# A change to a kernel

A Trainium2 kernel in raw Bass. Each change is traced through the code before it is run; then its result is given, and at the end why.

## The inputs

From the reference program:

~~~python
kernel_name = 'mk_prb_d4_jaxref_r4_5b6fe6'
~~~

The reference program's inputs, by name, type and shape:

~~~text
L0_attn_x: float32 [8, 512, 256]
L0_attn_Wq: float32 [256, 256]
L0_attn_bq: float32 [256]
L0_attn_Wk: float32 [256, 256]
L0_attn_bk: float32 [256]
L0_attn_Wv: float32 [256, 256]
L0_attn_bv: float32 [256]
L0_attn_Wo: float32 [256, 256]
L0_attn_bo: float32 [256]
L0_attn_J_attn: float32 [16, 16, 16]
L0_attn_lambda_attn: float32 []
L0_ffn_W1: float32 [1024, 256]
L0_ffn_b1: float32 [1024]
L0_ffn_W2: float32 [256, 1024]
L0_ffn_b2: float32 [256]
L0_ffn_scale: float32 []
L1_attn_Wq: float32 [256, 256]
L1_attn_Wk: float32 [256, 64]
L1_attn_Wv: float32 [256, 64]
L1_attn_Wo: float32 [256, 256]
L1_ffn_slot_init: float32 [64, 256]
L1_ffn_slot_scale: float32 [64, 1]
L1_ffn_w1: float32 [128, 512]
L1_ffn_b1: float32 [128]
L1_ffn_w2: float32 [64, 128]
L1_ffn_b2: float32 [64]
L1_ffn_gru_wih: float32 [768, 256]
L1_ffn_gru_whh: float32 [768, 256]
L1_ffn_gru_bih: float32 [768]
L1_ffn_gru_bhh: float32 [768]
L1_ffn_wv: float32 [256, 256]
L1_ffn_bv: float32 [256]
L1_ffn_wo: float32 [256, 256]
L1_ffn_bo: float32 [256]
L1_ffn_tau: float32 [1]
L2_attn_W_in: float32 [256, 1024]
L2_attn_conv_w: float32 [512, 1, 4]
L2_attn_W_x: float32 [512, 32]
L2_attn_W_dt: float32 [16, 512]
L2_attn_b_dt: float32 [512]
L2_attn_W_Bp: float32 [16, 512]
L2_attn_D_param: float32 [512]
L2_attn_W_out: float32 [512, 256]
L2_ffn_Wg: float32 [256, 8]
L2_ffn_W1: float32 [8, 256, 352]
L2_ffn_W2: float32 [8, 256, 352]
L2_ffn_W3: float32 [8, 352, 256]
L2_ffn_Ws1: float32 [256, 704]
L2_ffn_Ws2: float32 [256, 704]
L2_ffn_Ws3: float32 [704, 256]
L3_attn_Wq: float32 [256, 256]
L3_attn_Wk: float32 [256, 256]
L3_attn_Wv: float32 [256, 256]
L3_attn_Wo: float32 [256, 256]
L3_ffn_ln_gamma: float32 [256]
L3_ffn_ln_beta: float32 [256]
L3_ffn_fc1_q: int32 [256, 1024]
L3_ffn_fc1_scales: float32 [2, 1024]
L3_ffn_fc1_bias: float32 [1024]
L3_ffn_fc2_q: int32 [1024, 256]
L3_ffn_fc2_scales: float32 [8, 256]
L3_ffn_fc2_bias: float32 [256]
~~~

## The kernel

This version passes the check below. Parts that the changes do not touch are left out, as marked.

~~~python
from contextlib import ExitStack
import concourse.bass as bass
from concourse import mybir
F32 = mybir.dt.float32
BF16 = mybir.dt.bfloat16
F32R = mybir.dt.float32r
I32 = mybir.dt.int32
U32 = mybir.dt.uint32
ACT = mybir.ActivationFunctionType
ALU = mybir.AluOpType
AX = mybir.AxisListType.X
P = 128
# ... lines 13 to 16 left out
GROUPS, GH = 4, 4
# ... lines 18 to 44 left out
    def __init__(self, sem, per, start=1):
        self.sem, self.per, self.start = sem, per, start
    def at(self, l, it, k=0):
# ... lines 48 to 59 left out
        return self.full.at(l, it, sum(r is not None for _, r in self.plan[l][:self.order[l][name] + 1]))
# ... lines 61 to 69 left out
        for earlier in ([self.plan[l - 1]] if l else []) + ([self.plan[l]] if ROUNDS[l] > 1 else []):
# ... lines 71 to 78 left out
    def __init__(self, eng, sem, per, start=1):
        self.eng, self.sig, self.count = eng, Signal(sem, per, start), 0
    def begin(self, l, it):
        self.l, self.it, self.count = l, it, 0
# ... lines 83 to 88 left out
    def wait(self, k=None):
# ... lines 90 to 165 left out
def build(nc, d, out):
    ctx = ExitStack()
    with ctx:
# ... lines 169 to 172 left out
        def sem(name):
            return ctx.enter_context(nc.semaphore(name))
# ... lines 175 to 178 left out
        m_dram = dram("m_dram", [GROUPS, 8, SEQ])
        rows_dram = dram("rows_dram", [8, DIM])
        xg = dram("xg", [SPARE + (10 + EXPERTS) * P, DIM])
        yg_dram = dram("yg_dram", [2 * PAIRS * P, DIM])
        xl = sb("xl", [P, TT, DIM])
        xn = sb("xn", [P, TT, DIM + 4])
        whole_xnT = ExitStack()
        xnT = sb("xnT", [P, KT, SEQ], F32, whole_xnT)
        whole_xnT.close()
        xnT_low = sb("xnT_low", [P, KT, SEQ])
        xres = sb("xres", [P, TT, DIM])
        bias_bc = sb("bias_bc", [P, 2, DIM])
        ident = sb("ident", [P, P])
        ident_bf = sb("ident_bf", [P, P], BF16)
        stats = sb("stats", [P, TT, 6])
        mv = sb("mv", [P, TT, 2])
        veps = sb("veps", [P, TT])
        rstd = sb("rstd", [P, TT])
        mhalf = sb("mhalf", [P, TT])
        yidx = sb("yidx", [P, BATCH + 1, 8], I32)
        ycur = sb("ycur", [P, 8], I32)
        wrec = sb("wrec", [P, BATCH, 8])
        wcur = sb("wcur", [P, 8])
        hsT = sb("hsT", [P, KT, 64])
        ghb = sb("ghb", [P, 6, 64])
        attn = ExitStack()
        vext = sb("vext", [P, TT, NH, 32], F32, attn)
        vbias = sb("vbias", [P, DIM], F32, attn)
        heads = sb("heads", [P, TT, DIM], F32, attn)
        oc = sb("oc", [P, KT, SEQ], F32, attn)
        uraw = sb("uraw", [P, 2, SEQ], F32, attn)
        rt = sb("rt", [P, 2, TT, GH], F32, attn)
        nmax = sb("nmax", [P, 2, TT, GH], F32, attn)
        msplit = sb("msplit", [P, 2, TT, 2, GH], F32, attn)
        mrow = sb("mrow", [8, 2, SEQ], F32, attn)
        parts = sb("parts", [P, 2, 2, SEQ], F32, attn)
        full = ExitStack()
        probs = sb("probs", [P, 2, GH * SEQ], F32, full)
        banks = [ps(f"bank{i}") for i in range(2)]
        pairs = [ps(f"pair{i}", 1024) for i in range(2)]
        bank_u = ps("bank_u")
        bank_m = ps("bank_m")
        sc = Ring(sem, "sc", banks + [bank_m], plans(sc_plan0, sc_plan1, NOTHING, sc_plan3))
        st = Ring(sem, "st", pairs, plans(st_plan0, st_plan1, ST_PLAN2, st_plan3))
        pu = Ring(sem, "pu", [bank_u], plans(pu_plan1, pu_plan1, NOTHING, pu_plan1))
        s2 = Ring(sem, "s2", [bank_u, bank_m] + banks, plans(lambda front, back: [], lambda front, back: [], S2_PLAN, lambda front, back: []))
        def done(ring, l, it, name):
            p, u = ring.plan[l], ring.order[l][name]
            return ring.free[p[u][1]].at(l, it, sum(x == p[u][1] for _, x in p[:u + 1]))
        opened = {by: [] for by in ("sync", "gpsimd", "scalar", "vector", "tensor")}
        opened["tensor"] += [sc.full, st.full, pu.full, s2.full]
        for ring in (sc, st, pu, s2):
            opened["scalar"].append(ring.free["act"])
            opened["vector"].append(ring.free["dve"])
        def sig(name, per, by):
            signal = Signal(sem(name), spread(per))
            opened[by].append(signal)
            return signal
        def open_signals(eng, by):
            for signal in opened[by]:
                eng.sem_inc(signal.sem, 1)
        def normalised(n):
            return spread([n, n, {MAIN2: n}, {MAIN3: n}, {COMB: n}])
        x_loaded = Signal(sem("x_loaded"), normalised(16), 16)
        ln_moments = Signal(sem("ln_moments"), normalised(TT), TT)
        ln_rstd = Signal(sem("ln_rstd"), normalised(1), 1)
        xn_ready = Signal(sem("xn_ready"), normalised(TT), TT)
        xres_loaded = sig("xres_loaded", [16, 16, 16, 0], "sync")
        xres_ready = sig("xres_ready", [1, 1, 0, 1], "gpsimd")
        y_stored = sig("y_stored", [16] * LAYERS, "sync")
        split = sig("split", NSPLIT, "vector")
        parts_stored = [sig(f"parts_stored{i}", [(16 * SLOT0.count(i), 0), (16 * (i < 3), 0), 0, (16, 0)], "sync") for i in range(4)]
        stack_loaded = [sig(f"stack_loaded{g}", [(64, 0), (128, 0), 0, (128, 0)], "sync") for g in range(GROUPS)]
        kn_high = sig("kn_high", [(2, 0), 0, 0, 0], "vector")
        high_ready = sig("high_ready", [(6, 0), (3, 0), 0, (4, 0)], "scalar")
        m_ready = sig("m_ready", [(2, 2), (2, 2), 0, (2, 2)], "vector")
        m_stored = sig("m_stored", [(16, 48), (16, 48), 0, (16, 48)], "sync")
        m_loaded = [sig(f"m_loaded{i}", [(16 - 16 * i, 16 + 16 * i), (32 - 32 * i, 32 + 32 * i), 0, (32 - 32 * i, 32 + 32 * i)], "sync")
                    for i in range(2)]
        pv_done = sig("pv_done", [16, 16, 0, 4], "tensor")
# ... lines 259 to 264 stand in the diff
        fences = sem("fences")
        def maxima_order(l):
            return [2, 3] * BACK[l] + [0, 1] * FRONT[l]
        def maxima_ready(l, it, g):
            return m_ready.at(l, it, 0 if g == 1 else maxima_order(l).index(g) + 1)
        def max_rows_loaded(l, it, g):
            return m_loaded[g % 2].at(l, it, (2 if LAYER[l] in (1, 3) else 1) * (16 * (g // 2 + 1) if g % 2 else 8 * g))
        def score_at(l, i):
            return (2 * (i // (2 * TT)) + i % 2, i // 2 % TT) if LAYER[l] == 1 else (i // TT, i % TT)
        def stack_ready(l, it, g):
            return stack_loaded[g].at(l, it, 0 if g > (2 if LAYER[l] == 1 else 1) else stack_loaded[g].per[l])
        first_heads = sig("first_heads", [{PRE0: 64}, 0, 0, {PRE3: 128}], "sync")
        xl_kept = sig("xl_kept", [0, 0, 0, 1], "gpsimd")
        indices_ready = sig("indices_ready", [0, 0, 0, {PRE3: 1, MAIN3: 1}, {COMB: 1}], "gpsimd")
        rows_gathered = [Signal(sem(f"rows_gathered{t}"), spread([0, 0, 0, {PRE3: 32, MAIN3: 32}, {COMB: 32}]), 0) for t in range(TT)]
        def fence(eng):
            eng.sem_inc(fences, 1)
        block = ctx.enter_context(nc.Block())
        x_tok = d["x"].rearrange("b (t p) f -> b p t f", p=P)
        xs_tok = xs[:, :, :].rearrange("b (t p) f -> b p t f", p=P)
        out_tok = out.rearrange("b (t p) f -> b p t f", p=P)
        l0 = ExitStack()
        q_a = sb("q_a", [P, GROUPS, GH, SEQ], F32, l0)
        k_a = sb("k_a", [P, GROUPS, GH, SEQ], F32, l0)
        hid0 = sb("hid0", [P, 8, SEQ], F32, l0)
        kn32 = sb("kn32", [P, KT, SEQ], F32, l0)
        tq = sb("tq", [P, KT, SEQ], F32, l0)
        whole_w0 = ExitStack()
        wq0 = sb("wq0", [P, KT, DIM], F32, whole_w0)
        wk0 = sb("wk0", [P, KT, DIM], F32, whole_w0)
        wv0 = sb("wv0", [P, KT, DIM], F32, whole_w0)
        whole_w0.close()
        w0_low = sb("w0_low", [P, 3, KT, DIM], F32, l0)
        wo0 = sb("wo0", [P, KT, DIM], F32, l0)
        bq0 = sb("bq0", [P, KT], F32, l0)
        bk0 = sb("bk0", [P, KT], F32, l0)
        bq_4 = sb("bq_4", [P, KT], F32, l0)
        b10 = sb("b10", [P, 8], F32, l0)
        j_rows = sb("j_rows", [P, KT, HD], F32, l0)
        same_head = sb("same_head", [P, NH], F32, l0)
        lam = sb("lam", [P, 1], F32, l0)
        jbd = sb("jbd", [P, KT, HD, NH], F32, l0)
        w1_high = sb("w1_high", [P, KT, 1024], F32, l0)
        xnT_high0 = sb("xnT_high0", [P, KT, SEQ], F32, l0)
        w0_high = sb("w0_high", [P, 3, KT, DIM], F32, l0)
        whole_w1 = ExitStack()
        w1e = sb("w1e", [P, KT, 1024], F32, whole_w1)
        whole_w1.close()
        w1_low = sb("w1_low", [P, KT, 1024], F32, l0)
        w2e = sb("w2e", [P, 8, DIM], F32, l0)
        even_rows = sb("even_rows", [P, 4, DIM], F32, l0)
        odd_cols = sb("odd_cols", [P, KT, 8], F32, l0)
        lscale = sb("lscale", [P, 1], F32, l0)
        l0.close()
        rows_stored = sig("rows_stored", [(16, 0), 0, 0, 0], "sync")
        rows_loaded = [sig(f"rows_loaded{i}", [(16, 0), 0, 0, 0], "sync") for i in range(2)]
        w1_ready = sig("w1_ready", [(1, 0), 0, 0, 0], "vector")
        w2_ready = sig("w2_ready", [(0, 1), 0, 0, 0], "vector")
        w1_split = sig("w1_split", [(2, 0), 0, 0, 0], "gpsimd")
        turned_high = sig("turned_high", [(1, 0), 0, 0, 0], "scalar")
        w1_loaded = sig("w1_loaded", [{MAIN0: 16}, 0, 0, 0], "sync")
        w2_loaded = sig("w2_loaded", [{MAIN0: 16}, 0, 0, 0], "sync")
        def ln_stats(dve, l, it, step, k):
            dve.wait_ge(*(x_loaded.at(l, it, 16) if k else (x_loaded.sem, 16)))
            for t in range(TT):
                step.mark(nc.vector.bn_stats(stats[:, t, :], xl[:, t, :]))
            step.wait()
            fence(dve)
            for t in range(TT):
                nc.vector.bn_aggr(mv[:, t, :], stats[:, t, :]).then_inc(ln_moments.sem, 1)
        def ln_rsqrt(pool, l, it, step, k):
            pool.wait_ge(*(ln_moments.at(l, it, TT) if k else (ln_moments.sem, TT)))
            fence(pool)
            step.mark(nc.gpsimd.tensor_scalar(veps[:], mv[:, :, 1], EPS, None, ALU.add))
            step.wait()
            nc.gpsimd.tensor_tensor(rstd[:], veps[:], mhalf[:], ALU.pow).then_inc(ln_rstd.sem, 1)
        def ln_normalise(dve, l, it, k):
            dve.wait_ge(*(ln_rstd.at(l, it, 1) if k else (ln_rstd.sem, 1)))
            for t in range(TT):
                nc.vector.tensor_scalar(xn[:, t, 0:DIM], xl[:, t, :], mv[:, t, 0:1], rstd[:, t:t + 1],
# ... lines 345 to 354 left out
        def pe_project(pe, l, it, name, weight, m, width=P, rhs=None, offset=0, ring=sc):
# ... lines 356 to 409 left out
        def pe_weigh_values(pe, l, it, g, kt, kv=lambda g, h: GH * g + h):
            for hp in range(2):
                pe.wait_ge(*done(st, l, it, ("E", g, kt, hp)))
            if kt == 0:
                if g == 0:
                    pe.wait_ge(*done(st, l, it, "V"))
                for s in pu.vacated(l, it, ("U", g)):
                    pe.wait_ge(*s)
            for h in range(GH):
                ins = nc.tensor.matmul(bank_u[32 * h:32 * h + 32, :], vext[:, kt, kv(g, h), :],
                                       probs[:, kt % 2, h * SEQ:(h + 1) * SEQ], start=(kt == 0), stop=(kt == TT - 1))
            ins.then_inc(pv_done.sem, 1)
        def split0(i):
            slot = SLOT0[i]
            if slot < 2:
                return parts[:, slot, :, :]
            return oc[:, :, :] if slot == 2 else heads[:, :, :].rearrange("p (a t) f -> p a (t f)", a=2)
        def raw0(l, i):
            if i > 5:
                return kn32[:, i - 6, :]
            return st.tile(l, "JJ" if i > 3 else f"QK{i // 2}")[:, i % 2 * SEQ:(i % 2 + 1) * SEQ]
        def pe0(pe, l, it):
            front, back = FRONT[l], BACK[l]
            def q(g, h):
                return q_a[0:96, g, h, :]
            def k(g, h):
                return k_a[0:96, g, h, :]
            def pair(g, h):
                return k_a[0:98, g, h, :], q_a[0:98, g, h, :]
            def maxima(g, first, last):
                if back if g > 1 else front:
                    for i in range(first, last):
                        pe_scores(pe, l, it, g, i, q, k)
            def claim(name):
                for s in st.vacated(l, it, name):
                    pe.wait_ge(*s)
            def project(name, half, high, low, m, before_low=lambda: None):
                for n, (weight, turned) in enumerate(((high, xnT_high0), (low, xnT_high0), (high, xnT_low))):
                    if n == 2:
                        before_low()
                    for k_ in range(KT):
                        ins = nc.tensor.matmul(st.tile(l, name)[:, half * SEQ:(half + 1) * SEQ],
                                               weight[:, k_, m * P:(m + 1) * P].bitcast(F32R), turned[:, k_, :].bitcast(F32R),
                                               start=(n == 0 and k_ == 0), stop=(n == 2 and k_ == KT - 1))
                if half:
                    ins.then_inc(st.full.sem, 1)
            def values():
                claim("V")
                for t in range(TT):
                    at = slice(t * P, (t + 1) * P)
                    for n, (turned, weight) in enumerate(((xnT_high0, w0_high), (xnT_high0, w0_low), (xnT_low, w0_high))):
                        for k_ in range(KT):
                            ins = nc.tensor.matmul(st.tile(l, "V")[:, t * DIM:(t + 1) * DIM], turned[:, k_, at].bitcast(F32R),
                                                   weight[:, 2, k_, :].bitcast(F32R),
                                                   start=(n == 0 and k_ == 0), stop=(n == 2 and k_ == KT - 1))
                ins.then_inc(st.full.sem, 1)
            def turned_parts():
                pe.wait_ge(*done(st, l, it, "T"))
            if back:
                values()
                pe_max_rows(pe, l, it, 1)
                pe.wait_ge(*w1_split.at(l, it))
                fence(pe)
                for i in range(8):
                    if i % 2 == 0:
                        claim(("HH", i // 2))
                    project(("HH", i // 2), i % 2, w1_high, w1_low, i)
                    maxima(2, 2 * i, 2 * i + 2)
                maxima(3, 0, 2)
                for kt in range(TT - 1):
                    pe_scores_t(pe, l, it, 0, kt, pair, lambda: None)
                    if kt == 0:
                        pe_max_rows(pe, l, it, 2)
                        maxima(3, 2, 4)
                    if kt:
                        pe_weigh_values(pe, l, it, 0, kt - 1)
                maxima(3, 4, 6)
            if front:
                pe_transpose_xn(pe, l, it)
            if back:
                pe_weigh_values(pe, l, it, 0, TT - 2)
                pe_scores_t(pe, l, it, 0, TT - 1, pair, lambda: maxima(3, 6, 8))
# ... lines 492 to 498 stand in the diff
            if front:
                project("QK0", 1, w0_high[:, 0, :, :], w0_low[:, 0, :, :], 1)
            maxima(3, 10, 12)
            if front:
                claim("QK1")
                project("QK1", 0, w0_high[:, 1, :, :], w0_low[:, 1, :, :], 0)
            maxima(3, 12, 14)
            if front:
# ... lines 507 to 512 stand in the diff
                if front:
                    for k_ in range(KT):
                        ins = nc.tensor.matmul(st.tile(l, "JJ")[:, m * SEQ:(m + 1) * SEQ],
                                               jbd[:, k_, 8 * m:8 * m + 8, :].rearrange("p e h -> p (e h)"),
                                               tq[:, k_, :], start=(k_ == 0), stop=(k_ == KT - 1))
                    if m:
                        ins.then_inc(st.full.sem, 1)
            maxima(3, 14, 16)
            if back:
                pe_weigh_values(pe, l, it, 0, TT - 1)
                for kt in range(TT):
                    pe_scores_t(pe, l, it, 1, kt, pair, lambda: None)
                    if kt == 2:
                        pe_max_rows(pe, l, it, 3)
                    if kt:
                        pe_weigh_values(pe, l, it, 1, kt - 1)
                    if kt == 2:
                        pe_turn_sums(pe, l, it, 0)
                if not front:
                    pe_slots(pe, l)
            for kt in range(TT):
                if back:
                    pe_scores_t(pe, l, it, 2, kt, pair, lambda: maxima(0, max(0, 4 * kt - 4), max(0, 4 * kt - 2)))
                    pe_weigh_values(pe, l, it, 2 if kt else 1, (kt - 1) % TT)
                else:
                    maxima(0, max(0, 4 * kt - 4), max(0, 4 * kt - 2))
                maxima(0, max(0, 4 * kt - 2), 4 * kt)
                if back and kt == 1:
                    pe_turn_sums(pe, l, it, 1)
            if back and not front:
                pe_slot_gates(pe, l)
            for kt in range(TT):
                if back:
                    pe_scores_t(pe, l, it, 3, kt, pair, lambda: None)
                if kt < 2:
                    maxima(0, 12 + 2 * kt, 14 + 2 * kt)
                if front and kt == TT - 1:
                    pe_max_rows(pe, l, it, 0)
                if back:
                    pe_weigh_values(pe, l, it, 3 if kt else 2, (kt - 1) % TT)
                if back and kt == 2:
                    pe_turn_sums(pe, l, it, 2)
            if back:
                for s in st.vacated(l, it, "OUT"):
                    pe.wait_ge(*s)
                pe.wait_ge(*w2_ready.at(l, it, 1))
                pe.wait_ge(*done(st, l, it, ("HH", 3)))
            for t in range(TT):
                for i in range(8):
                    if back:
                        nc.tensor.matmul(st.tile(l, "OUT")[:, t * DIM:(t + 1) * DIM], hid0[:, i, t * P:(t + 1) * P],
                                         w2e[:, i, :], start=(i == 0 and t % 2 == 0), stop=False)
                    if i % 2:
                        maxima(1, 4 * t + i // 2, 4 * t + i // 2 + 1)
                if back and t == 0:
                    pe_weigh_values(pe, l, it, 3, TT - 1)
                if back and t == 1:
                    pe_turn_sums(pe, l, it, GROUPS - 1)
                if back and t == 2:
                    pe_turn_heads(pe, l, it)
            if back:
                pe_out_heads(pe, l, it, wo0)
        def pe_weigh(pe, l, it, n, kv=lambda g, h: GH * g + h):
            pe_weigh_values(pe, l, it, n // TT, n % TT, kv)
        def pe_turn_sums(pe, l, it, g):
            for s in sc.vacated(l, it, ("DT", g)):
                pe.wait_ge(*s)
            fence(pe)
            pe.wait_ge(*done(pu, l, it, ("U", g)))
            for t in range(TT):
                ins = nc.tensor.transpose(sc.tile(l, ("DT", g))[:, t * P:(t + 1) * P], uraw[:, g % 2, t * P:(t + 1) * P],
                                          ident[:])
            ins.then_inc(sc.full.sem, 1)
        def pe_turn_heads(pe, l, it):
            for s in st.vacated(l, it, "OT"):
                pe.wait_ge(*s)
            fence(pe)
            pe.wait_ge(*heads_ready.at(l, it, GROUPS))
            for f in range(KT):
                for t in range(TT):
# ... lines 593 to 595 left out
        def pe_out_heads(pe, l, it, weight, after=lambda t: None):
# ... lines 597 to 623 left out
        def act_exp(act, l, it, g, kt, hp, n=2 * SEQ):
# ... lines 625 to 630 left out
        def act0(act, l, it, step):
# ... lines 632 to 669 left out
            if front:
                if not back:
                    act_turned_high(act, l, it)
                for i in range(4):
# ... lines 674 to 676 left out
                    bias, raw = (bk0, bk0) if side else (bq_4, bq0)
# ... lines 678 to 695 left out
        def dve_values(dve, l, it, bias, n=NH):
# ... lines 697 to 733 left out
        def dve0(dve, l, it, step):
# ... lines 735 to 742 left out
            def low(i):
# ... lines 744 to 748 left out
                if i < 4:
                    bias = bk0 if i > 1 else bq_4
# ... lines 751 to 876 left out
        def sp_stack(sp, l, it, g, side, tile, size, width, heads, loaded=None):
# ... lines 878 to 957 left out
        def sp0(sp, l, it):
# ... lines 959 to 965 left out
            def stack(g):
                if back:
                    sp.wait_ge(*st.filled(l, it, ("E", g, TT - 1, 1)))
                for side, tile in enumerate((q_a, k_a)):
# ... lines 970 to 999 left out
            if front:
# ... lines 1001 to 1005 left out
                else:
                    sp_first_stack(sp, l, (q_a, k_a), 2 * DIM, 2 * HD)
# ... lines 1008 to 1192 left out
                        ins = nc.tensor.matmul(sc.tile(l, ("S", g, i + j))[:], q(g, h)[:, qt * P:(qt + 1) * P].bitcast(F32R),
                                               k(g, h).bitcast(F32R), start=True, stop=True)
# ... lines 1195 to 1202 left out
                    nc.tensor.matmul(sc.tile(l, ("S", g, i))[:], q(g, h)[:, qt * P:(qt + 1) * P].bitcast(F32R),
                                     k(g, h).bitcast(F32R), start=True, stop=True).then_inc(sc.full.sem, 1)
# ... lines 1205 to 1698 left out
                        ins = nc.tensor.matmul(sc.tile(l, ("S", g, i + side))[:, (n + 1) * DIM - width:(n + 1) * DIM],
                                               q_3[rows, g, hp, qt * P:(qt + 1) * P].bitcast(F32R),
                                               k_3[rows, g, hp, first:first + width].bitcast(F32R), start=True, stop=True)
# ... lines 1702 to 1910 left out
        def dve_combine(dve, l, it, step, moments=False):
# ... lines 1912 to 1941 left out
                        here = sc.tile(l, ("S", g, i))[:, n * DIM + at:(n + 1) * DIM]
# ... lines 1943 to 2116 left out
        before = sb("before", [P, P], F32, mamba)
# ... lines 2118 to 2222 left out
        def pe_product_split(pe, l, it, tile, high, low, at, n=P, first=False):
# ... lines 2224 to 2230 left out
        def pe_project_split(pe, l, it, name, high, low, at, n=P, first=False):
# ... lines 2232 to 2691 left out
            nc.vector.tensor_tensor(mid[:, n, :], s2.tile(l, b)[:, 0:352], gate[:, n, :], ALU.mult).then_inc(mid_ready.sem, 1)
            dve.wait_ge(*mid_ready.at(l, it, 1 if l == MPRE or n else 2))
            dve.sem_inc(s2.free["dve"].sem, 1)
        def dve_blocks_begin(dve):
            dve_block_mid(dve, MPRE, 0, "A0", "B0", 0)
        def dve_blocks(dve, it):
            l = MMAIN
            for n in range(2):
                dve_block_mid(dve, l, it, ("A", n), ("B", n), 1 - n)
                dve.wait_ge(*st.filled(l, it, ("Y", n)))
                fence(dve)
                dve.wait_ge(*block_stored[n].at(l, it))
                nc.vector.tensor_copy(y_out[:, n, :], st.tile(l, ("Y", n))[:, 0:DIM]).then_inc(st.free["dve"].sem, 1)
        def pool_first_rows(pool, step):
            l = COMB
            step.begin(l, 0)
            for n in range(2):
                pool.wait_ge(*block_stored[n].at(l, 0))
            for free in s2.free.values():
                pool.wait_ge(*free.at(l, 0))
            pool_gather_rows(pool, l, 0)
            ln_rsqrt(pool, l, 0, step, 1)
            step.end()
        def dve_first_rows(dve, step):
            l = COMB
            step.begin(l, 0)
            dve_combine(dve, l, 0, step, True)
            ln_normalise(dve, l, 0, 1)
            step.end()
        loads0 = [(wq0, d["wq0"]), (wk0, d["wk0"]), (bq0, d["bq0"]), (bk0, d["bk0"]), (j_rows, d["j0"]),
                  (same_head, d["same_head"]), (lam, bc("lam0", 1)), (lscale, bc("scale0", 1))]
        loads0b = [(w1e, d["w1"]), (wv0, d["wv0"]), (vbias, bc("bv0", DIM)), (b10, d["b10"]), (w2e, d["w2"]), (wo0, d["wo0"])]
        N0 = 16 * len(loads0)
        @block.sync
        def _(sp):
            open_signals(sp, "sync")
            sp.dma_start(xl[:], x_tok[0]).then_inc(x_loaded.sem, 16)
            sp.dma_start(ident[:], d["ident"]).then_inc(ident_loaded, 16)
            for dst, src in loads0:
                sp.dma_start(dst[:], src).then_inc(consts, 16)
            for dst, src in loads0b:
                sp.dma_start(dst[:], src).then_inc(consts_b, 16)
            sp.dma_start(bias_bc[:, 0, :], bc("bo0", DIM)).then_inc(consts_b, 16)
            sp.dma_start(bias_bc[:, 1, :], bc("b20", DIM)).then_inc(consts_b, 16)
            sp0(sp, PRE0, 0)
            with sp.Fori(0, BATCH - 2) as it:
                sp0(sp, MAIN0, it)
            sp0(sp, MAIN0, BATCH - 2)
            sp0(sp, POST0, 0)
            sp_setup1b(sp)
            sp1(sp, PRE1, 0)
            with sp.Fori(0, BATCH - 1) as it:
                sp1(sp, MAIN1, it)
            sp_setup2(sp)
            sp1(sp, POST1, 0)
            sp_setup2b(sp)
            with sp.Fori(0, BATCH - 1) as it:
                sp2(sp, MAIN2, it)
            sp2(sp, LAST2, 0)
            with sp.Fori(0, PAIRS) as it:
                sp_blocks(sp, it)
            sp_load_base(sp, COMB, 0)
            sp.wait_ge(*s2.free["act"].at(COMB, 0))
            sp.wait_ge(*s2.free["dve"].at(COMB, 0))
            sp.wait_ge(*st.free["dve"].at(COMB, 0))
            sp3(sp, PRE3, 0)
            with sp.Fori(0, BATCH - 1) as it:
                sp3(sp, MAIN3, it)
            sp3(sp, POST3, 0)
            sp.wait_ge(y_stored.sem, y_stored.start + 16 * BATCH * LAYERS)
        @block.gpsimd
        def _(pool):
            open_signals(pool, "gpsimd")
            step = Chain(pool, sem("pool_step"), spread([1, 1, {MAIN2: 1}, {PRE3: 1, MAIN3: 2, POST3: 0}, {COMB: 1}]), 2)
            nc.gpsimd.memset(mhalf[:], -0.5).then_inc(step.sig.sem, 1)
            pool.wait_ge(step.sig.sem, 1)
            pool.wait_ge(ln_moments.sem, TT)
            fence(pool)
            nc.gpsimd.tensor_scalar(veps[:], mv[:, :, 1], EPS, None, ALU.add).then_inc(step.sig.sem, 1)
            pool.wait_ge(step.sig.sem, 2)
# ... lines 2772 to 2777 stand in the diff
            nc.gpsimd.tensor_copy(w0_high[:, 2, :, :].bitcast(F32R), wv0[:]).then_inc(pool_setup, 1)
            pool.wait_ge(pool_setup, 4)
            nc.gpsimd.tensor_tensor(w0_low[:, 2, :, :].bitcast(F32R), wv0[:], w0_high[:, 2, :, :], ALU.subtract).then_inc(pool_setup, 1)
            pool0(pool, PRE0, 0, step)
            with pool.Fori(0, BATCH - 1) as it:
                pool0(pool, MAIN0, it, step)
            pool0(pool, POST0, 0, step)
            pool.wait_ge(loaded1b, N1B)
            pool1(pool, PRE1, 0, step)
            with pool.Fori(0, BATCH - 1) as it:
                pool1(pool, MAIN1, it, step)
            pool1(pool, POST1, 0, step)
            pool_split_weights(pool)
            pool.wait_ge(loaded2, N2)
            with pool.Fori(0, BATCH - 1) as it:
                pool2(pool, MAIN2, it, step)
            pool2(pool, LAST2, 0, step)
            pool_blocks_begin(pool)
            with pool.Fori(0, PAIRS) as it:
                pool_blocks(pool, it)
            pool_first_rows(pool, step)
            pool_setup3(pool)
            pool.wait_ge(pool_set3, 2)
            pool3(pool, PRE3, 0, step)
            pool_split3(pool)
            with pool.Fori(0, BATCH - 1) as it:
                pool3(pool, MAIN3, it, step)
            pool3(pool, POST3, 0, step)
        @block.scalar
        def _(act):
            open_signals(act, "scalar")
            step = Chain(act, sem("act_step"), spread([0, 0, {MAIN2: CT, LAST2: CT}, 0]))
            act.sem_inc(step.sig.sem, 1)
# ... lines 2811 to 2817 stand in the diff
                act0(act, MAIN0, it, step)
            act0(act, POST0, 0, step)
            act.wait_ge(dve_set1, 5)
            act1(act, PRE1, 0, step)
            act.wait_ge(loaded1b, N1B)
            with act.Fori(0, BATCH - 1) as it:
                act1(act, MAIN1, it, step)
            act1(act, POST1, 0, step)
            act_copy_split(act, PRE2, 0)
            act.wait_ge(dve_set2, N_SET2)
            act.wait_ge(weights_split, 4)
            with act.Fori(0, BATCH - 1) as it:
                act2(act, MAIN2, it, step)
            act2(act, LAST2, 0, step)
            act_blocks_begin(act)
            for c in range(CHUNKS):
                act_setup3(act, c)
                with act.Fori(PAIRS // CHUNKS * c, PAIRS // CHUNKS * (c + 1)) as it:
                    act_blocks(act, it)
            act.wait_ge(dve_set3, N_SET3)
            act3(act, PRE3, 0, step)
            with act.Fori(0, BATCH - 1) as it:
                act3(act, MAIN3, it, step)
            act3(act, POST3, 0, step)
        @block.vector
        def _(dve):
            open_signals(dve, "vector")
            step = Chain(dve, sem("dve_step"), spread(STEPS_DVE), TT)
            dve.wait_ge(x_loaded.sem, 16)
            for t in range(TT):
                nc.vector.bn_stats(stats[:, t, :], xl[:, t, :]).then_inc(step.sig.sem, 1)
            dve.wait_ge(step.sig.sem, TT)
            fence(dve)
            for t in range(TT):
                nc.vector.bn_aggr(mv[:, t, :], stats[:, t, :]).then_inc(ln_moments.sem, 1)
            ln_normalise(dve, 0, 0, 0)
# ... lines 2854 to 2870 stand in the diff
                dve0(dve, MAIN0, it, step)
            dve0(dve, POST0, 0, step)
            dve1(dve, PRE1, 0, step)
            with dve.Fori(0, BATCH - 1) as it:
                dve1(dve, MAIN1, it, step)
            dve1(dve, POST1, 0, step)
            dve_setup2(dve)
            dve.wait_ge(dve_set2, N_SET2)
            dve_split_x(dve, PRE2, 0)
            dve_stack2(dve)
            with dve.Fori(0, BATCH - 1) as it:
                dve2(dve, MAIN2, it, step)
            dve2(dve, LAST2, 0, step)
            dve_blocks_begin(dve)
            for c in range(CHUNKS):
                with dve.Fori(PAIRS // CHUNKS * c, PAIRS // CHUNKS * (c + 1)) as it:
                    dve_blocks(dve, it)
                dve_setup3(dve, c)
            dve_first_rows(dve, step)
            dve.wait_ge(pool_set3, 2)
            dve3(dve, PRE3, 0, step)
            with dve.Fori(0, BATCH - 1) as it:
                dve3(dve, MAIN3, it, step)
            dve3(dve, POST3, 0, step)
        @block.tensor
        def _(pe):
            open_signals(pe, "tensor")
            pe.wait_ge(ident_loaded, 16)
            pe.wait_ge(pool_setup, 1)
# ... lines 2900 to 2906 stand in the diff
            pe.wait_ge(dve_set1, 5)
            pe1(pe, PRE1, 0)
            pe.wait_ge(loaded1b, N1B)
            with pe.Fori(0, BATCH - 1) as it:
                pe1(pe, MAIN1, it)
            pe1(pe, POST1, 0)
            pe_transpose_xn(pe, PRE2, 0)
            pe.wait_ge(dve_set2, N_SET2)
            pe.wait_ge(weights_split, 4)
            for ring in (sc, pu):
                for free in ring.free.values():
                    pe.wait_ge(*free.at(PRE2, 0))
            with pe.Fori(0, BATCH - 1) as it:
                pe2(pe, MAIN2, it)
            pe2(pe, LAST2, 0)
            pe_blocks_begin(pe)
            with pe.Fori(0, PAIRS) as it:
                pe_blocks(pe, it)
            for free in s2.free.values():
                pe.wait_ge(*free.at(PRE3, 0))
            pe.wait_ge(dve_set3, N_SET3)
            pe.wait_ge(pool_set3, 2)
            pe3(pe, PRE3, 0)
            pe.wait_ge(pool_set3, 4)
            with pe.Fori(0, BATCH - 1) as it:
                pe3(pe, MAIN3, it)
            pe3(pe, POST3, 0)
def kernel(**inputs):
    import numpy as np
    from concourse import bacc
    from concourse.bass_utils import run_bass_kernel_spmd
    def arr(name):
        return np.ascontiguousarray(inputs[name])
    def by_rows(w):
        return np.ascontiguousarray(w.reshape(-1, P, w.shape[-1]).transpose(1, 0, 2))
    def columns(b):
        return np.ascontiguousarray(b.reshape(-1, P).T)
    def dim_major(w):
        return w.reshape(NH, HD, *w.shape[1:]).swapaxes(0, 1).reshape(w.shape)
    a = {
        "x": arr("L0_attn_x"),
        "ident": np.eye(P, dtype=np.float32),
        "wq0": by_rows(dim_major(arr("L0_attn_Wq")).T),
        "wk0": by_rows(dim_major(arr("L0_attn_Wk")).T),
        "wv0": by_rows(arr("L0_attn_Wv").T),
        "wo0": by_rows(arr("L0_attn_Wo").T),
        "bq0": columns(dim_major(arr("L0_attn_bq"))),
        "bk0": columns(dim_major(arr("L0_attn_bk"))),
        "bv0": arr("L0_attn_bv"),
        "bo0": arr("L0_attn_bo"),
        "j0": by_rows(arr("L0_attn_J_attn").swapaxes(0, 1).reshape(DIM, HD)),
        "same_head": np.tile(np.eye(NH, dtype=np.float32), (P // NH, 1)),
        "lam0": arr("L0_attn_lambda_attn").reshape(1),
        "w1": by_rows(arr("L0_ffn_W1").T),
        "b10": columns(arr("L0_ffn_b1")),
        "w2": by_rows(arr("L0_ffn_W2").T),
        "b20": arr("L0_ffn_b2"),
        "scale0": arr("L0_ffn_scale").reshape(1),
    }
    def even_odd(w, heads):
        return w.reshape(DIM, heads, HD // 2, 2).transpose(0, 3, 2, 1).reshape(DIM, heads * HD)
    def both_orders(w):
        return np.concatenate([w, w[:, 32:], w[:, :32]], axis=1)
    inverse = (1.0 / 10000.0 ** (np.arange(0, DIM, 2, dtype=np.float32) / np.float32(DIM))).astype(np.float32)
    angle = np.arange(SEQ, dtype=np.float32)[:, None] * inverse[None, :]
    angle_q = angle.reshape(SEQ, NH, HD // 2).transpose(2, 1, 0).reshape(P, SEQ)
    angle_k = np.repeat(angle[:, :HD // 2].T, 4, axis=0)
    w1_1 = arr("L1_ffn_w1")
    a |= {
        "wq1": by_rows(even_odd(arr("L1_attn_Wq"), NH)),
        "wk1": by_rows(both_orders(even_odd(arr("L1_attn_Wk"), 4))).reshape(P, KT, 2, 64),
        "wv1": by_rows(arr("L1_attn_Wv")),
        "wo1": by_rows(arr("L1_attn_Wo")),
        "cos1": np.cos(angle_q) / np.float32(HD), "sin1": np.sin(angle_q) / np.float32(HD),
        "turn_k": np.stack([np.tile(np.cos(angle_k), (2, 1)), np.concatenate([-np.sin(angle_k), np.sin(angle_k)])], axis=1),
        "w1x": by_rows(w1_1[:, :DIM].T), "w1s": by_rows(w1_1[:, DIM:].T),
        "b11": columns(arr("L1_ffn_b1")),
        "w21": np.ascontiguousarray(arr("L1_ffn_w2").T),
        "b21": arr("L1_ffn_b2"),
        "tau": arr("L1_ffn_tau"),
# ... lines 2987 to 3025 left out
    after = np.where(key > query, 0, low)
# ... lines 3027 to 3054 left out
~~~

## The check

Each version is built for the chip and then run in the instruction-level simulator with its race detector on. The run must end, and the outputs must be finite and agree with the reference within bounds. A version can fail by a data race, a semaphore race, a deadlock, NaN or inf, wrong values, a read of memory that it has not written, or a refusal by the build. The simulator fills memory that was never written with NaN and refuses most reads of bytes that still belong to an earlier tile.

## Change 1, to the kernel above

~~~diff
--- before.py
+++ after.py
@@ -259,6 +259,7 @@
         heads_ready = sig("heads_ready", NGROUPS, "vector")
         consts, consts_b = sem("consts"), sem("consts_b")
         N0B = 16 * 8
+        ones_set = sem("ones_set")
         weights_high0 = sem("weights_high0")
         dve_setup, ident_loaded = sem("dve_setup"), sem("ident_loaded")
         pool_setup = sem("pool_setup")
@@ -492,7 +493,7 @@
             if front:
                 pe.wait_ge(*turned_high.at(l, it, 1))
                 if not back:
-                    pe.wait_ge(dve_setup, 7)
+                    pe.wait_ge(dve_setup, 4)
                 claim("QK0")
                 project("QK0", 0, w0_high[:, 0, :, :], w0_low[:, 0, :, :], 0, turned_parts)
             maxima(3, 8, 10)
@@ -507,6 +508,8 @@
                 project("QK1", 1, w0_high[:, 1, :, :], w0_low[:, 1, :, :], 1)
             if front:
                 claim("JJ")
+                if not back:
+                    pe.wait_ge(dve_setup, 7)
                 fence(pe)
                 pe.wait_ge(*high_ready.at(l, it, 2))
             for m in range(KT):
@@ -2772,6 +2775,9 @@
             nc.gpsimd.tensor_tensor(rstd[:], veps[:], mhalf[:], ALU.pow).then_inc(ln_rstd.sem, 1)
             nc.gpsimd.memset(xn[:, :, DIM:DIM + 1], 1.0).then_inc(pool_setup, 1)
             nc.gpsimd.memset(vext[:, :, :, HD:32], 1.0).then_inc(pool_setup, 1)
+            pool.wait_ge(pool_setup, 2)
+            nc.gpsimd.memset(k_a[96:98, :, :, :], 1.0).then_inc(ones_set, 1)
+            pool.wait_ge(ones_set, 1)
             pool.wait_ge(dve_setup, 7)
             pool.wait_ge(consts_b, N0B)
             nc.gpsimd.tensor_tensor(bias_bc[:, 0, :], bias_bc[:, 0, :], bias_bc[:, 1, :], ALU.add).then_inc(pool_setup, 1)
@@ -2811,7 +2817,7 @@
             act.wait_ge(consts, N0)
             for i, (w, scale) in enumerate(((wq0, 0.25), (wk0, 1.0))):
                 nc.scalar.activation(w0_high[:, i, :, :].bitcast(F32R), w[:], ACT.Copy, scale=scale).then_inc(weights_high0, 1)
-            act.wait_ge(dve_setup, 7)
+            act.wait_ge(dve_setup, 2)
             act0(act, PRE0, 0, step)
             act.wait_ge(consts_b, N0B)
             with act.Fori(0, BATCH - 1) as it:
@@ -2854,17 +2860,16 @@
             dve.wait_ge(consts, N0)
             dve.wait_ge(ident_loaded, 16)
             nc.vector.tensor_copy(ident_bf[:], ident[:]).then_inc(dve_setup, 1)
+            nc.vector.tensor_scalar(bq_4[:], bq0[:], 0.25, None, ALU.mult).then_inc(dve_setup, 1)
             dve.wait_ge(weights_high0, 2)
             nc.vector.scalar_tensor_tensor(w0_low[:, 0, :, :].bitcast(F32R), wq0[:], 0.25, w0_high[:, 0, :, :], ALU.mult,
                                            ALU.subtract).then_inc(dve_setup, 1)
             nc.vector.tensor_tensor(w0_low[:, 1, :, :].bitcast(F32R), wk0[:], w0_high[:, 1, :, :], ALU.subtract).then_inc(dve_setup, 1)
-            nc.vector.tensor_scalar(bq_4[:], bq0[:], 0.25, None, ALU.mult).then_inc(dve_setup, 1)
             nc.vector.tensor_scalar(same_head[:], same_head[:], lam[:, 0:1], None, ALU.mult).then_inc(dve_setup, 1)
             dve.wait_ge(dve_setup, 5)
             for k in range(KT):
                 nc.vector.tensor_tensor(jbd[:, k, :, :], j_rows[:, k, :, None].to_broadcast([P, HD, NH]),
                                         same_head[:, None, :].to_broadcast([P, HD, NH]), ALU.mult).then_inc(dve_setup, 1)
-            nc.vector.memset(k_a[96:98, :, :, :], 1.0).then_inc(dve_setup, 1)
             dve0(dve, PRE0, 0, step)
             dve.wait_ge(pool_setup, 3)
             with dve.Fori(0, BATCH - 1) as it:
@@ -2900,7 +2905,7 @@
             pe0(pe, PRE0, 0)
             pe.wait_ge(consts_b, N0B)
             pe.wait_ge(pool_setup, 5)
-            pe.wait_ge(dve_setup, 8)
+            pe.wait_ge(ones_set, 1)
             with pe.Fori(0, BATCH - 1) as it:
                 pe0(pe, MAIN0, it)
             pe0(pe, POST0, 0)
~~~

### Trace

1. The hunks, in order:
   - New semaphore `ones_set`.
   - `pe0`, front without back: the wait before QK0 drops from `dve_setup` 7 to 4.
   - `pe0`, JJ: gains a wait for `dve_setup` 7.
   - Pool: waits `pool_setup` 2, sets `k_a[96:98]` to 1.0, increments `ones_set` and waits for it.
   - ACT: the wait before `act0(PRE0)` drops from 7 to 2.
   - DVE: the `bq_4` product moves ahead of `weights_high0`, and the `k_a` memset goes.
   - PE, before the MAIN0 loop: `dve_setup` 8 becomes `ones_set` 1.

2. Recount of `dve_setup`. Before: ident_bf 1, w0_low[0] 2, w0_low[1] 3, bq_4 4, same_head 5, jbd, memset. The old final wait of 8 makes the jbd loop two trips (KT = 2): 6 and 7, memset 8. After: ident_bf 1, bq_4 2, w0_low[0] 3, w0_low[1] 4, same_head 5, jbd[0] 6, jbd[1] 7. The total is 7. Printed waits are 4 and 7 (PE), 7 (pool), 2 (ACT), 5 (DVE). None exceeds 7. All increments come from VectorE, whose queue the Trainium skill calls strict FIFO, so each value names one prefix.

3. PE at QK0. `project` reads `w0_high[:, 0]`, `w0_low[:, 0]`, `xnT_high0` and, after `turned_parts`, `xnT_low`. At 4 both w0_low halves are complete. Does 4 also cover `w0_high`? DVE passes `dve.wait_ge(weights_high0, 2)` before the increment to 3, so both ACT copies precede it. QK1 reads index 1 of the same buffers, count 4. `xnT_high0` has `turned_high.at(l, it, 1)`. Closed.

4. `w0_low` lies on the bytes of `wq0`, `wk0`, `wv0` because `whole_w0.close()` precedes it. Could the earlier release of ACT or PE touch raw weights being overwritten? ACT's reads of wq0 and wk0 are finished by `weights_high0` 2, and DVE overwrites only after that. Slice 2 is written by pool after its own waits, unchanged. PRE0 is front only, so `values()` is not run there.

5. PE at JJ reads `jbd` and `tq`. For PRE0 the order is `claim("JJ")`, wait 7, fence, `high_ready` 2. Value 7 is jbd[1]. MAIN0 has back set and skips this wait, but PE already passed 7 in PRE0 on the same queue. The old wait of 8 also implied 7; nothing is lost.

6. ACT at 2. The printed act0 line `bias, raw = (bk0, bk0) if side else (bq_4, bq0)` uses bq_4, now complete at 2, and the rest from `consts`, waited for. Does ACT need anything with a later number? It consumes QK tiles through PE, which waits for 4. The act0 body is partly left out; no printed line there reads same_head, jbd or w0_low. ACT's destination `xnT_high0` and the others are separate allocations from the buffers still being set up.

7. The moved bq_4 reads `bq0`, loaded under `dve.wait_ge(consts, N0)` just above. Its neighbours, the ident_bf copy and the w0_low subtraction, share no bytes with it. A DVE reader in dve0 (`bias = bk0 if i > 1 else bq_4`) is behind `dve.wait_ge(dve_setup, 5)`. That wait also still covers same_head before jbd reads it. The semaphore wait answers the skill's same-engine read-after-write warning.

8. Is there a cycle? ACT issues both weight copies before waiting for 2; DVE reaches 2 before waiting for the copies. PE waits for 4 and 7, which DVE reaches with no PE help. Pool's `pool_setup` 2 comes from its two preceding memsets, and `ones_set` from its own memset. No cycle.

9. The pool memset: SBUF fp32, partitions 96 and 97, an operation GpSimd supports. It touches no PSUM. Does any reader or writer precede it? PRE0 maxima use `k_a[0:96, ...]`; the 98-row form `pair` runs only under `back`, first in MAIN0. PE waits for `ones_set` before that loop. `pool_setup` 5 also follows pool's own wait for `ones_set`. Stack DMAs into k_a feed the score rows, disjoint from 96:98 if the ones rows are to survive, as they had to before; the slices are left out.

10. Later tenants of k_a's bytes come no earlier than POST0. Anything ordered behind PE's last k_a reads is behind `ones_set` transitively. DVE no longer owns the memset, and it reads no k_a in printed lines. `ones_set` has one increment, so no wait is ambiguous. The total semaphore count cannot be formed from the printed lines; growth is one.

11. Weighing: every lowered threshold matches the renumbered producers. The riskiest access is MAIN0's read of `k_a[96:98]`, closed by `pe.wait_ge(ones_set, 1)`; next is jbd, closed by the moved wait for 7. Residual doubt lies only in unprinted bodies. The forecast is a pass.

Verdict before the run: it passes the check (chance of passing: 90 in 100).

### Result

The version passed the check. It also gave the right result on a Trainium2 chip.

## Why change 1 passed

A near version failed with a data race:

~~~text
RaceCondition: Serialization hazard (Pool instruction with Q7 core 6 writing SBUF partitions 96-111 then Pool instruction with Q7 core 0 writing SBUF partitions 96-111): the earlier instruction is Pool instruction #10 and engine Pool is only synchronized with Pool instructions through #7 when the current instruction issues; two Q7 cores both reading, or both writing, the same 16 SBUF partitions at the same time can corrupt data and hang the Pool engine (seen on trn2 hardware). Make the Pool engine wait for the earlier instruction's completion before it issues the current one.
Earlier instruction:
[cut]
~~~

From that version to this one:

~~~diff
--- before.py
+++ after.py
@@ -2776,5 +2776,7 @@
             nc.gpsimd.memset(xn[:, :, DIM:DIM + 1], 1.0).then_inc(pool_setup, 1)
             nc.gpsimd.memset(vext[:, :, :, HD:32], 1.0).then_inc(pool_setup, 1)
+            pool.wait_ge(pool_setup, 2)
             nc.gpsimd.memset(k_a[96:98, :, :, :], 1.0).then_inc(ones_set, 1)
+            pool.wait_ge(ones_set, 1)
             pool.wait_ge(dve_setup, 7)
             pool.wait_ge(consts_b, N0B)
~~~

The easiest place to break was the Pool queue itself. The change moves the `k_a[96:98, :, :, :]` memset from VectorE, which has no Q7 cores, to Pool. Its operand starts at partition 96, so Q7 core 0 serves partitions 96-111. The two memsets before it, on `xn` and `vext`, start at partition 0, so core 6 serves those partitions there.

The deciding rule comes from the message: two Q7 cores both reading or both writing the same 16 partitions at once can corrupt data and hang Pool. The skill page supports it: consecutive Pool instructions are no barrier between cores.

The near version lacked both Pool waits. Its message has core 6 writing 96-111, then core 0 writing 96-111, with Pool synchronized only through #7 when the second issues. The current instruction is the `k_a` memset; #10 is likely one of the two setup memsets, since the message is cut. `pool.wait_ge(pool_setup, 2)` orders both of them first.

`pool.wait_ge(ones_set, 1)` guards the other side, where the `bias_bc` add starts at partition 0 again. No run with only that wait missing is shown (not run).

The lowered `dve_setup` waits hold on the recount: 2 covers `bq_4`, 4 covers the two `w0_low` slices that VectorE writes (0 and 1), 7 covers both `jbd` slices.

The trace in hindsight. Steps 2, 3, 5 and 6 decide the `dve_setup` side and recount correctly: seven increments, with 2, 4 and 7 matching their consumers. Step 8 treats the two new Pool waits only as possible cycle members, and step 9 asks who touches `k_a` without comparing the start-96 memset with its start-0 Pool neighbours, so the Q7 core overlap was missed.

Step 11 is false in "The riskiest access is MAIN0's read of `k_a[96:98]`": the near run failed at the Pool issue of that memset, closed by `pool.wait_ge(pool_setup, 2)`.

Steps 6, 9 and 10 lean on left-out bodies and an untotalled semaphore count; the pass settles those for the simulator, and the correct chip result agrees.

To carry over. When a Pool instruction whose operand starts at a partition other than 0 is placed among Pool instructions starting at 0, map the Q7 cores from each start partition.
